# A change to a kernel

A Trainium2 kernel in raw Bass. Each change is traced through the code before it is run; then its result is given, and at the end why.

## The inputs

From the reference program:

~~~python
kernel_name = 'mk_hybrid_d1_jaxref_r8_9e6b59'
~~~

The reference program's inputs, by name, type and shape:

~~~text
L0_attn_a_x: float32 [8, 256, 256]
L0_attn_a_w_qkv: float32 [256, 768]
L0_attn_a_w_out: float32 [256, 256]
L0_attn_a_q_gain: float32 [16]
L0_attn_b_key: float32 [2, 256, 256]
L0_attn_b_value: float32 [2, 256, 256]
L0_attn_b_Wqkv: float32 [768, 256]
L0_attn_b_Wproj: float32 [256, 256]
L0_attn_b_bproj: float32 [256]
L0_ffn_router_w: float32 [256, 64]
L0_ffn_router_bias: float32 [64]
L0_ffn_wg: float32 [64, 256, 64]
L0_ffn_wu: float32 [64, 256, 64]
L0_ffn_wd: float32 [64, 64, 256]
L0_ffn_swg: float32 [2, 256, 256]
L0_ffn_swu: float32 [2, 256, 256]
L0_ffn_swd: float32 [2, 256, 256]
~~~

## The kernel

This version passes the check below. Parts that the changes do not touch are left out, as marked.

~~~python
from contextlib import ExitStack
import numpy as np
import concourse.bass as bass
from concourse import mybir
F32 = mybir.dt.float32
BF16 = mybir.dt.bfloat16
I32 = mybir.dt.int32
U32 = mybir.dt.uint32
ALU = mybir.AluOpType
ACT = mybir.ActivationFunctionType
AX = mybir.AxisListType
P = 128
B, S, D = 8, 256, 256
NT = B * S // P
TB = S // P
KC = D // P
H, HD = 16, 16
VW = 32
E, FF, K = 64, 64, 4
SH = 512
SC = SH // P
TERMS = [(0, 0), (0, 1), (1, 0), (1, 1), (0, 2), (2, 0)]
KR = len(TERMS) * HD
# ... lines 24 to 30 stand in the diff
    def __call__(self, run, count):
# ... lines 32 to 38 stand in the diff
        step(s, s % unroll, flags(s))
    with eng.Fori(0, loops) as i:
        for j in range(unroll):
            step(i * unroll + (first + j), (first + j) % unroll, [True] * (depth + 1))
    for s in range(first + loops * unroll, items + depth):
        step(s, s % unroll, flags(s))
def build(nc, t):
    with ExitStack() as ctx:
        def sb(name, shape, dt=F32):
            return ctx.enter_context(nc.sbuf_tensor(name, shape, dt))
        def signal(name, per_run=0):
            return Signal(ctx.enter_context(nc.semaphore(name)), per_run)
# ... lines 51 to 56 left out
        xn = sb("xn", [P, TB, D])
        xt = sb("xt", [P, KC, S])
        ident = sb("ident", [P, P])
        cb = sb("cb", [P, 2048 + 5 * P], BF16)
# ... lines 61 to 67 stand in the diff
        wv = [sb(f"wv{r}", [P, KC, D]) for r in range(2)]
        wo = [sb(f"wo{r}", [P, KC, D]) for r in range(2)]
        bproj = sb("bproj", [P, D])
        rw = sb("rw", [P, KC, E])
# ... lines 72 to 83 left out
        v_all = big[:, 0:NT * D].rearrange("p (i h d) -> p i h d", i=NT, h=H)
        xn_all = big[:, 0:NT * D].rearrange("p (i d) -> p i d", i=NT)
        xnt_all = big[:, NT * D:].rearrange("p (c n) -> p c n", c=KC)
        y_all = big[:, NT * D:].rearrange("p (i d) -> p i d", i=NT)
        arena = sb("arena", [P, 12288])
        qs = [arena[:, 4096 * i:4096 * i + 2048].bitcast(BF16).rearrange("p (h n) -> p h n", h=H) for i in range(3)]
# ... lines 90 to 102 stand in the diff
        gring = [arena[:, 7680 + 256 * i:7936 + 256 * i] for i in range(GRING)]
# ... lines 104 to 115 stand in the diff
        yrow = tmp[:, 5632:6144]
        yt = tmp[:, 6144:6656]
        ybuf = [arena[:, 512 * i:512 * i + 512] for i in range(2)]
# ... lines 119 to 139 left out
        base = tmp[:, 1856:1920]
        one64 = tmp[:, 1920:1984]
        cmp = tmp[:, 1984:2048]
# ... lines 143 to 148 stand in the diff
        cast_done, setup_done = signal("cast_done"), signal("setup_done")
        phase_end = signal("phase_end")
        stat_done = signal("stat_done")
        ve_ready, rstd_ready = signal("ve_ready", 2), signal("rstd_ready", 2)
        xn_ready, xT_done, xt_ready = signal("xn_ready", 16), signal("xT_done", 8), signal("xt_ready", 8)
# ... lines 154 to 160 stand in the diff
        stack_in = [signal(f"stack_in{i}", 16 * len(TERMS) * 2 * (3 if i < 2 else 2)) for i in range(3)]
        vb_ready, vpad = signal("vb_ready", 8), signal("vpad", 1)
        s1_done, mx_ready, mT_done = signal("s1_done", 128), signal("mx_ready", 128), signal("mT_done", 8)
        nm1_ready, rm_ready, nm2_ready, nm_ready = (signal(n, 8) for n in ("nm1_ready", "rm_ready", "nm2_ready", "nm_ready"))
        s2_done, exp_ready, pv_done = signal("s2_done", 128), signal("exp_ready", 128), signal("pv_done", 128)
# ... lines 166 to 173 left out
        zeroed, scattered = signal("zeroed"), signal("scattered", 16 * NT * K)
# ... lines 175 to 189 stand in the diff
        for r in range(2):
            CONSTS += [(wqk[r][:, :, :], f"wqk{r}"), (wv[r][:, :, :], f"wv{r}"), (wo[r][:, :, :], f"wo{r}")]
        x_tiles = t["x"].rearrange("b (t p) d -> p (b t) d", p=P)
        out_tiles = t["out"].rearrange("b (t p) d -> p (b t) d", p=P)
        parts = t["parts"]
        xd, yd = t["xd"], t["yd"]
        epsu = sb("epsu", [P, 1])[:, :]
# ... lines 197 to 203 left out
        def barrier(e, name):
            barriers[name] = barriers.get(name, 0) + 1
# ... lines 206 to 212 stand in the diff
        def _(sp):
            sp.dma_start(X[:, :, :], x_tiles).then_inc(x_in.sem, 16)
            for dst, name in CONSTS:
                sp.dma_start(dst, t[name]).then_inc(consts_in.sem, 16)
            sp.wait_ge(setup_done.sem, 1)
# ... lines 218 to 227 stand in the diff
                            src = parts[bass.ds(b, 1), term[side], side * D:(side + 1) * D, :].rearrange(
                                "a (h d) n -> d (a h) n", d=HD)
                            sp.dma_start(dst[HD * n:HD * n + HD, :, :], src).then_inc(stack_in[i].sem, 16)
                sp.wait_ge(*parts_stored(r, 16 * B))
                load_stack(0, 0)
                load_stack(1, 1)
                with sp.Fori(0, 2) as it:
                    for j in range(3):
                        b = it * 3 + (2 + j)
                        sp.wait_ge(*s2_done(r, (b - 2) * H + 1))
                        load_stack(b, (2 + j) % 3)
# ... lines 239 to 258 stand in the diff
                sp.wait_ge(tile_final.sem, NT + i + TB)
                sp.dma_start(out_tiles[:, i:i + TB, :], X[:, i:i + TB, :]).then_inc(stored.sem, 16)
            sp.wait_ge(stored.sem, 16 * NT // TB)
        @block.gpsimd
        def _(pool):
# ... lines 264 to 267 left out
                pool.tensor_tensor(rstd[:, :], ve[:, :], mhalf[:, :], ALU.pow).then_inc(rstd_ready.sem, 1)
            for r in range(2):
                rsqrt_variance(r, 1)
                pool.wait_ge(*v_out(r, 8))
                pool.wait_ge(*parts_stored(r, 128))
                for i in range(3):
                    pool.memset(vb[i][:, :, :, HD:HD + 1], 1.0)
                    pool.memset(vb[i][:, :, :, HD + 1:VW], 0.0).then_inc(vpad.sem, 1)
                pool.wait_ge(vpad.sem, 1 + 3 * (r + 1))
                def copy_v(b, i):
                    pool.tensor_copy(vb[i][:, :, :, 0:HD], v_all[:, bass.ds(b * TB, TB), :, :]).then_inc(vb_ready.sem, 1)
                copy_v(0, 0)
                copy_v(1, 1)
                with pool.Fori(0, 2) as it:
                    for j in range(3):
                        b = it * 3 + (2 + j)
                        pool.wait_ge(*pv_done(r, (b - 2) * H + 1))
# ... lines 285 to 295 left out
                with pool.Fori(0, B) as b:
                    pool.wait_ge(*rn_ready(r, 2 * b + 2))
                    pool.tensor_copy(xn_all[:, bass.ds(b * TB, TB), :], xn[:, :, :]).then_inc(rcopy_done.sem, 1)
                    pool.wait_ge(*rt_ready(r, b + 1))
                    pool.tensor_copy(xnt_all[:, :, bass.ds(b * S, S)], xt[:, :, :]).then_inc(rcopy_done.sem, 1)
                pool.wait_ge(zeroed.sem, 16)
                pool.wait_ge(*rcopy_done(r, 2 * B))
                for i in range(NT):
                    if i % 4 == 0:
                        pool.wait_ge(*slot_ready(r, i // 4 + 1))
# ... lines 306 to 320 stand in the diff
                        if n >= GRING:
                            pool.wait_ge(*g_used(r, n - GRING + 1))
                        pool.indirect_dma_start(gring[n % GRING], None, yd[:, :],
                                                bass.IndirectOffsetOnAxis(ap=slot[:, i, k:k + 1], axis=0)).then_inc(g_in[n % GRING].sem, 16)
        @block.tensor
        def _(pe):
            pe.wait_ge(consts_in.sem, 16 * len(CONSTS))
            pe.wait_ge(cast_done.sem, 1)
            for r in range(2):
                barrier(pe, "pe")
                def project_step(s, i, has):
                    if has[0]:
                        pe.wait_ge(*xn_ready(r, s * 2 + 2))
                        pe.wait_ge(*xt_ready(r, s))
                        for tt in range(TB):
                            for c in range(KC):
# ... lines 337 to 342 stand in the diff
                            for j in range(2):
                                col = side * D + j * P
                                for c in range(KC):
# ... lines 346 to 351 stand in the diff
                                mm = pe.matmul(ps[3][:, tt * D:(tt + 1) * D], xt[:, c, tt * P:(tt + 1) * P],
# ... lines 353 to 370 stand in the diff
                        n = 16 * len(TERMS) * 2
                        b3 = s // 3 if isinstance(s, int) else None
                        pe.wait_ge(*stack_in[i](r, n * (b3 + 1) if b3 is not None else stack_count(s, i, n)))
                    pe.wait_ge(*mx_ready(r, s * H + max(h - 1, 0)))
# ... lines 375 to 387 left out
                def probs(s, i, h):
# ... lines 389 to 393 left out
                    for kb in range(TB):
# ... lines 395 to 398 left out
                        mm = pe.matmul(out, esel[0:96, h, :], nm[0:96, q0:S], start=False, stop=not causal(r))
                        if causal(r):
                            mm = pe.matmul(bank[:, kb * S:kb * S + P], identb, mask_t, start=False, stop=True)
                    mm.then_inc(s2_done.sem, 1)
                def weigh(s, i, h):
# ... lines 404 to 410 left out
                    for kb in range(TB):
                        q0 = kb * P if causal(r) else 0
                        mm = pe.matmul(bank[32 * j:32 * j + VW, q0:S], vb[i][:, kb, h, :],
# ... lines 414 to 477 left out
                def route_step(s, i, has):
                    if has[0]:
                        pe.wait_ge(*rn_ready(r, s * 2 + 2))
                        pe.wait_ge(*rt_ready(r, s))
                        for tt in range(TB):
                            for c in range(KC):
                                mm = pe.transpose(ps[0][:, c * S + tt * P:c * S + tt * P + P],
# ... lines 485 to 489 left out
                        for tt in range(TB):
                            for c in range(KC):
                                mm = pe.matmul(ps[1 + i][:, tt * E:(tt + 1) * E], xt[:, c, tt * P:(tt + 1) * P],
# ... lines 493 to 510 left out
                def shared_step(s, i, has):
                    for half in range(2):
                        if has[0]:
                            pe.wait_ge(*sg_ready(r, s * 2 + half if half == 0 else s * 2))
                            for w, bank in ((swg, ps[half]), (swu, ps[2 + half])):
                                for j in range(2):
                                    ch = half * 2 + j
                                    for c in range(KC):
                                        mm = pe.matmul(bank[:, j * S:(j + 1) * S], w[:, c, ch * P:(ch + 1) * P],
                                                       xnt_all[:, c, bass.ds(s * S, S)], start=(c == 0), stop=(c == KC - 1))
                            mm.then_inc(gu_done.sem, 1)
                    if has[1]:
                        pe.wait_ge(*sg_ready(r, s * 2))
                        pe.wait_ge(*sx_added(r, s - 1))
                        for tt in range(TB):
                            for ch in range(SC):
                                mm = pe.matmul(ps[4][:, tt * D:(tt + 1) * D], sg[1 - i][:, ch, tt * P:(tt + 1) * P],
                                               swd[:, ch, :], start=(ch == 0), stop=(ch == SC - 1))
                        mm.then_inc(sd_done.sem, 1)
                pipeline(pe, B, 1, 2, shared_step)
                barrier(pe, "pe")
# ... lines 532 to 541 stand in the diff
                        pe.wait_ge(*w_in[i1](r, ring_count(j, i1)))
                        pe.wait_ge(*ext_ready(r, j + 1))
                        pe.wait_ge(*eh_ready(r, j - 1 if not isinstance(j, int) or j else 0))
                        for c in range(KC):
# ... lines 546 to 568 stand in the diff
                return act.activation(dst, src, ACT.Copy)
            act.wait_ge(setup_done.sem, 2)
# ... lines 571 to 606 stand in the diff
                        for h in range(H):
                            b = s - 1
                            act.wait_ge(*s2_done(r, b * H + h + 1))
                            act.wait_ge(*pv_done(r, b * H + max(h - 3, 0)))
# ... lines 611 to 648 left out
                def shared_step(s, i, has):
                    if has[0]:
                        for half in range(2):
                            act.wait_ge(*gu_done(r, s * 2 + half + 1))
# ... lines 653 to 655 left out
                pipeline(act, B, 1, 2, shared_step)
                barrier(act, "act")
                def expert_step(s, i, has):
# ... lines 659 to 676 stand in the diff
            dve.memset(epsu, EPS_UNIT).then_inc(setup_done.sem, 1)
            dve.wait_ge(consts_in.sem, 16 * len(CONSTS))
            dve.tensor_copy(cb[:, :], cload).then_inc(cast_done.sem, 1)
# ... lines 680 to 691 left out
            def normalise(b, done):
                for tt in range(TB):
                    at = bass.ds(b * TB + tt, 1)
                    dve.tensor_scalar(xn[:, tt, :], X[:, at, :].rearrange("p a d -> p (a d)"),
                                      mv[:, at, 0:1].rearrange("p a o -> p (a o)"), rstd[:, at],
                                      ALU.subtract, ALU.mult).then_inc(done.sem, 1)
            for r in range(2):
                barrier(dve, "dve")
                make_rstd(r, 1)
# ... lines 701 to 742 stand in the diff
                def group(s, g):
# ... lines 744 to 749 left out
                    dve.reciprocal(rs3, o4[:, :, :, HD:HD + 1]).then_inc(rs_ready.sem, 1)
# ... lines 751 to 913 left out
                def shared_step(s, i, has):
# ... lines 915 to 926 left out
                    if has[1]:
                        dve.wait_ge(*sd_done(r, s))
                        xb = X[:, bass.ds((s - 1) * TB, TB), :]
                        dve.tensor_tensor(xb, xb, ps[4][:, :].rearrange("p (t d) -> p t d", t=TB), ALU.add).then_inc(sx_added.sem, 1)
                pipeline(dve, B, 1, 2, shared_step)
                barrier(dve, "dve")
                def expert_step(s, i, has):
                    if has[1]:
                        j, i1 = s - 1, (i - 1) % ERING
                        dve.wait_ge(*eth_ready(r, j + 1))
# ... lines 937 to 958 stand in the diff
                        dve.wait_ge(*g_in[n % GRING](r, 16 * (n // GRING + 1)))
                        if k:
                            dve.wait_ge(*g_used(r, n))
                        dve.scalar_tensor_tensor(out=X[:, i, :], in0=gring[n % GRING], scalar=comb[:, i, k:k + 1],
                                                 in1=X[:, i, :], op0=ALU.mult, op1=ALU.add).then_inc(g_used.sem, 1)
                    dve.wait_ge(*g_used(r, i * K + K))
# ... lines 965 to 970 left out
def constants():
    eye = np.eye(P, dtype=np.float32)
    cload = np.zeros((P, 2048 + 5 * P), np.float32)
    sel = cload[:, 0:2048].reshape(P, H, P)
    for part in range(3):
        for h in range(H):
            sel[32 * part + h, h, :] = 1.0
    row, col = np.arange(P)[:, None], np.arange(P)[None, :]
    for i, m in enumerate((eye, np.where(col > row, -1e30, 0.0), np.where(row > col, -1e30, 0.0), row < col, np.ones((P, P)))):
        cload[:, 2048 + i * P:2048 + (i + 1) * P] = m
    half = HD // 2
    rotm = np.zeros((P, P), np.float32)
    for m in range(P):
        rotm[m + half if m % HD < half else m - half, m] = -1.0 if m % HD < half else 1.0
    inv = np.float32(10000.0) ** (-np.arange(half, dtype=np.float32) / np.float32(half))
# ... lines 986 to 992 stand in the diff
def layout(v):
    g = {k: np.asarray(a) for k, a in v.items()}
    a = dict(constants())
# ... lines 996 to 1012 left out
def kernel(**inputs):
# ... lines 1014 to 1019 left out
    t["parts"] = nc.dram_tensor("parts", (B, 3, 2 * D, S), BF16, kind="Internal").ap()
    t["xd"] = nc.dram_tensor("xd", (SLOTS, D), F32, kind="Internal").ap()
    t["yd"] = nc.dram_tensor("yd", (SLOTS, D), F32, kind="Internal").ap()
# ... lines 1023 to 1025 left out
~~~

## The check

Each version is built for the chip and then run in the instruction-level simulator with its race detector on. The run must end, and the outputs must be finite and agree with the reference within bounds. A version can fail by a data race, a semaphore race, a deadlock, NaN or inf, wrong values, a read of memory that it has not written, or a refusal by the build. The simulator fills memory that was never written with NaN and refuses most reads of bytes that still belong to an earlier tile.

## Change 1, to the kernel above

~~~diff
--- before.py
+++ after.py
@@ -24,7 +24,7 @@
 NTILE = B * S * K // P + E
 SLOTS = NTILE * P
 EPS_LN, EPS_UNIT = 1e-5, 1e-6
-GRING, ERING, YRING = 8, 8, 4
+GRING, ERING = 8, 8
 class Signal:
     def __init__(self, sem, per_run):
         self.sem, self.per_run = sem, per_run
@@ -32,7 +32,7 @@
         value = count + run * self.per_run
         return self.sem, (max(value, 0) if isinstance(value, int) else value)
 def pipeline(eng, items, depth, unroll, step):
-    first = 8 if depth > 1 else depth + 1
+    first = 2 * depth
     loops = (items - first) // unroll
     flags = lambda s: [0 <= s - d < items for d in range(depth + 1)]
     for s in range(first):
@@ -61,7 +61,8 @@
         esel = cb[:, 0:2048].rearrange("p (h k) -> p h k", h=H)
         identb, mask_s, mask_t, ltri, onesb = (cb[:, 2048 + i * P:2048 + (i + 1) * P] for i in range(5))
         rotm = sb("rotm", [P, P])
-        blk = sb("blk", [P, P])
+        headsum = sb("headsum", [P, 32])
+        headsel = sb("headsel", [P, 2 * KC, P])
         cs = sb("cs", [P, 2, S])
         gain = sb("gain", [P, KC])
         wqk = [sb(f"wqk{r}", [P, KC, 2 * D]) for r in range(2)]
@@ -90,13 +91,8 @@
         ks = [arena[:, 4096 * i + 2048:4096 * i + 4096].bitcast(BF16).rearrange("p (h n) -> p h n", h=H) for i in range(3)]
         cload = arena[:, 0:2048 + 5 * P]
         wring = [arena[:, 384 * i:384 * i + 384] for i in range(ERING)]
-        xring = [arena[:, 3072 + 256 * i:3328 + 256 * i] for i in range(ERING)]
-        yring = [arena[:, 5120 + 256 * i:5376 + 256 * i] for i in range(YRING)]
-        xdt = [arena[:, 6144 + 256 * i:6400 + 256 * i].rearrange("p (c n) -> p c n", c=KC) for i in range(2)]
-        eth = [arena[:, 6656 + 64 * i:6720 + 64 * i] for i in range(2)]
-        eg = [arena[:, 6784 + 64 * i:6848 + 64 * i] for i in range(2)]
-        eh = [arena[:, 6912 + 128 * i:7040 + 128 * i] for i in range(2)]
-        eht = [arena[:, 7168 + 128 * i:7296 + 128 * i] for i in range(2)]
+        xpair = [arena[:, 3072 + 512 * i:3584 + 512 * i].rearrange("p (t d) -> p t d", t=2) for i in range(ERING // 2)]
+        ypair = [arena[:, 5120 + 512 * i:5632 + 512 * i].rearrange("p (t d) -> p t d", t=2) for i in range(ERING // 2)]
         sth = arena[:, 7680:8704]
         sga = arena[:, 8704:9728]
         sg = [arena[:, 9728 + 1024 * i:10752 + 1024 * i].rearrange("p (c n) -> p c n", c=SC) for i in range(2)]
@@ -104,12 +100,12 @@
         tmp = sb("tmp", [P, 8192])
         qr = [tmp[:, 0:1024], tmp[:, 1024:2048]]
         sq = tmp[:, 2048:3072]
-        nrm = tmp[:, 3072:4096]
-        rinv = tmp[:, 4096:5120]
-        qf = tmp[:, 5120:6144]
-        res = tmp[:, 6144:7168]
-        rt = tmp[:, 7168:7680]
-        pt = sb("pt", [P, 3, 4 * S], BF16)
+        nrm = tmp[:, 3072:3328]
+        rinv = tmp[:, 3328:3584]
+        qf = [tmp[:, 3584:4608], tmp[:, 4608:5632]]
+        res = tmp[:, 5632:6656]
+        rt = tmp[:, 6656:7168]
+        pt = [arena[:, 8192 + 1536 * i:9728 + 1536 * i].bitcast(BF16).rearrange("p (s n) -> p s n", s=3) for i in range(2)]
         prob = [tmp[:, 512 * i:512 * i + 512] for i in range(4)]
         vb = [tmp[:, 2048 + 1024 * i:3072 + 1024 * i].rearrange("p (t h w) -> p t h w", t=TB, h=H) for i in range(3)]
         ot = [tmp[:, 5120 + 256 * i:5376 + 256 * i] for i in range(2)]
@@ -143,6 +139,11 @@
         tef = tmp[:, 2048:2049]
         slotf = tmp[:, 2052:2068]
         slotmap = tmp[:, 4096:5120]
+        xdt = [tmp[:, 5120 + 256 * i:5376 + 256 * i].rearrange("p (c n) -> p c n", c=KC) for i in range(2)]
+        eth = [tmp[:, 5632 + 64 * i:5696 + 64 * i] for i in range(2)]
+        eg = [tmp[:, 5760 + 64 * i:5824 + 64 * i] for i in range(2)]
+        eh = [tmp[:, 5888 + 128 * i:6016 + 128 * i] for i in range(4)]
+        eht = [tmp[:, 6400 + 128 * i:6528 + 128 * i] for i in range(2)]
         zero = sb("zero", [P, D])
         ps = [ctx.enter_context(nc.psum_tensor(f"ps{i}", [P, 512], F32)) for i in range(8)]
         consts_in, x_in = signal("consts_in"), signal("x_in")
@@ -154,7 +155,7 @@
         qk_done, qk_raw = signal("qk_done", 16), signal("qk_raw", 16)
         v_done, v_out = signal("v_done", 8), signal("v_out", 8)
         sq_ready, ss_done, nrm_ready = signal("sq_ready"), signal("ss_done"), signal("nrm_ready")
-        rinv_ready, qn_ready, rot_done = signal("rinv_ready"), signal("qn_ready"), signal("rot_done")
+        rinv_ready, spread_done, qn_ready, rot_done = signal("rinv_ready"), signal("spread_done"), signal("qn_ready"), signal("rot_done")
         rope_ready, qf_ready = signal("rope_ready"), signal("qf_ready")
         p1_ready, res_ready, p2_ready, p3_ready = (signal(n, 8) for n in ("p1_ready", "res_ready", "p2_ready", "p3_ready"))
         parts_stored = signal("parts_stored", 128)
@@ -175,15 +176,15 @@
         gu_done, sth_ready, sga_ready, sg_ready = signal("gu_done", 16), signal("sth_ready", 16), signal("sga_ready", 16), signal("sg_ready", 16)
         sd_done, sx_added = signal("sd_done", 8), signal("sx_added", 8)
         w_in = [signal(f"w_in{i}", 16 * NTILE // ERING) for i in range(ERING)]
-        xd_in = [signal(f"xd_in{i}", 16 * NTILE // ERING) for i in range(ERING)]
-        y_out = [signal(f"y_out{i}", 16 * NTILE // YRING) for i in range(YRING)]
+        xd_in = [signal(f"xd_in{i}", 16 * NTILE // ERING) for i in range(ERING // 2)]
+        y_out = [signal(f"y_out{i}", 16 * NTILE // ERING) for i in range(ERING // 2)]
         eT_done, ext_ready, egu_done, eth_ready = (signal(n, NTILE) for n in ("eT_done", "ext_ready", "egu_done", "eth_ready"))
         eg_ready, eh_ready, hT_done, eht_ready = (signal(n, NTILE) for n in ("eg_ready", "eh_ready", "hT_done", "eht_ready"))
         ed_done, ya_ready, yv_ready = (signal(n, NTILE) for n in ("ed_done", "ya_ready", "yv_ready"))
         g_in = [signal(f"g_in{i}", 16 * NT * K // GRING) for i in range(GRING)]
         g_used = signal("g_used", NT * K)
         tile_final, stored = signal("tile_final", NT), signal("stored")
-        CONSTS = [(cload, "cload"), (ident[:, :], "ident"), (rotm[:, :], "rotm"), (blk[:, :], "blk"),
+        CONSTS = [(cload, "cload"), (ident[:, :], "ident"), (rotm[:, :], "rotm"), (headsum[:, :], "headsum"), (headsel[:, :, :], "headsel"),
                   (cs[:, :, :], "cs"), (gain[:, :], "gain"), (bproj[:, :], "bproj"), (rw[:, :, :], "rw"),
                   (rb[:, :], "rb"), (iot[:, :], "iot"), (jcol[:, :], "jcol"), (swg[:, :, :], "swg"),
                   (swu[:, :, :], "swu"), (swd[:, :, :], "swd")]
@@ -206,7 +207,9 @@
             e.drain().then_inc(phase_end.sem, 1)
             e.wait_ge(phase_end.sem, 3 * barriers[name])
         def stored_count(j, i):
-            return 16 * max(j // YRING, 0) if isinstance(j, int) else (j - i) * (16 // YRING)
+            return 16 * max(j // ERING, 0) if isinstance(j, int) else (j - i) * (16 // ERING)
+        def down_bank(i, half):
+            return ps[((5, 6), (7, 1))[i % 2][half]]
         def causal(r):
             return r == 0
         @block.sync
@@ -218,10 +221,12 @@
             zsrc = zero[:, :].rearrange("p (a d) -> p a d", a=1).broadcast_to([P, NTILE, D])
             sp.dma_start(xd.rearrange("(p a) d -> p a d", a=NTILE), zsrc).then_inc(zeroed.sem, 16)
             for r in range(2):
-                with sp.Fori(0, B) as b:
-                    sp.wait_ge(*p3_ready(r, b + 1))
-                    sp.dma_start(parts[bass.ds(b, 1)].rearrange("a s (c p) n -> p (a s) c n", p=P),
-                                 pt[:, :, :].rearrange("p s (c n) -> p s c n", c=4)).then_inc(parts_stored.sem, 16)
+                with sp.Fori(0, B // 2) as it:
+                    for j in range(2):
+                        b = it * 2 + j
+                        sp.wait_ge(*p3_ready(r, b + 1))
+                        sp.dma_start(parts[bass.ds(b, 1)].rearrange("a s (c p) n -> p (a s) c n", p=P),
+                                     pt[j].rearrange("p s (c n) -> p s c n", c=4)).then_inc(parts_stored.sem, 16)
                 def load_stack(b, i):
                     for side, dst in ((0, qs[i]), (1, ks[i])):
                         for n, term in enumerate(TERMS):
@@ -239,20 +244,12 @@
                 def load_weights(j, i):
                     ev = sp.value_load(te[0:1, bass.ds(j, 1)], min_val=0, max_val=E - 1)
                     sp.dma_start(wring[i], t["we"][bass.ds(ev, 1)].rearrange("a p n -> p (a n)")).then_inc(w_in[i].sem, 16)
-                def load_rows(j, i):
-                    sp.dma_start(xring[i], xd[bass.ds(j * P, P), :]).then_inc(xd_in[i].sem, 16)
                 sp.wait_ge(*te_ready(r, 1))
                 for j in range(ERING):
                     load_weights(j, j)
-                sp.wait_ge(*scattered(r, 16 * NT * K))
-                sp.wait_ge(zeroed.sem, 16)
-                for j in range(ERING):
-                    load_rows(j, j)
                 with sp.Fori(0, NTILE // ERING - 1) as it:
                     for i in range(ERING):
                         j = it * ERING + (ERING + i)
-                        sp.wait_ge(*eT_done(r, j - (ERING - 1)))
-                        load_rows(j, i)
                         sp.wait_ge(*ed_done(r, j - (ERING - 1)))
                         load_weights(j, i)
             for i in range(0, NT, TB):
@@ -306,15 +303,26 @@
                     for k in range(K):
                         pool.indirect_dma_start(xd[:, :], bass.IndirectOffsetOnAxis(ap=slot[:, i, k:k + 1], axis=0),
                                                 xn_all[:, i, :], None).then_inc(scattered.sem, 16)
-                def store_tile(j, i):
-                    pool.wait_ge(*ya_ready(r, j + 1))
-                    pool.wait_ge(*yv_ready(r, j + 1))
-                    pool.dma_start(yd[bass.ds(j * P, P), :], yring[i]).then_inc(y_out[i].sem, 16)
-                with pool.Fori(0, NTILE // YRING) as it:
-                    for i in range(YRING):
-                        store_tile(it * YRING + i, i)
-                for i in range(YRING):
-                    pool.wait_ge(*y_out[i](r, 16 * NTILE // YRING))
+                PAIRS, PR = NTILE // 2, ERING // 2
+                def load_rows(q, i):
+                    pool.dma_start(xpair[i], xd[bass.ds(q * 2 * P, 2 * P), :].rearrange("(t p) d -> p t d", p=P)).then_inc(xd_in[i].sem, 16)
+                def store_results(q, i):
+                    pool.wait_ge(*ya_ready(r, q * 2 + 2))
+                    pool.wait_ge(*yv_ready(r, q * 2 + 2))
+                    pool.dma_start(yd[bass.ds(q * 2 * P, 2 * P), :].rearrange("(t p) d -> p t d", p=P), ypair[i]).then_inc(y_out[i].sem, 16)
+                pool.wait_ge(*scattered(r, 16 * NT * K))
+                for q in range(PR):
+                    load_rows(q, q)
+                with pool.Fori(0, PAIRS // PR - 1) as it:
+                    for i in range(PR):
+                        q = it * PR + i
+                        pool.wait_ge(*eT_done(r, q * 2 + 2))
+                        load_rows(q + PR, i)
+                        store_results(q, i)
+                for i in range(PR):
+                    store_results(PAIRS - PR + i, i)
+                for i in range(ERING // 2):
+                    pool.wait_ge(*y_out[i](r, 16 * NTILE // ERING))
                 for i in range(NT):
                     for k in range(K):
                         n = i * K + k
@@ -337,6 +345,14 @@
                                 mm = pe.transpose(ps[0][:, c * S + tt * P:c * S + tt * P + P],
                                                   xn[:, tt, c * P:(c + 1) * P], ident[:, :])
                         mm.then_inc(xT_done.sem, 1)
+                    if has[1] and r == 0:
+                        pe.wait_ge(sq_ready.sem, s)
+                        pe.wait_ge(nrm_ready.sem, s - 1)
+                        for c in range(2 * KC):
+                            mm = pe.matmul(ps[4][32 * c:32 * c + 32, 0:S], headsum[:, :], sq[:, c * S:(c + 1) * S],
+                                           start=True, stop=True)
+                        mm.then_inc(ss_done.sem, 1)
+                    if has[0]:
                         pe.wait_ge(*xt_ready(r, s + 1))
                         for side in range(2):
                             pe.wait_ge(*qk_raw(r, s * 2))
@@ -346,6 +362,14 @@
                                     mm = pe.matmul(ps[1 + side][:, j * S:(j + 1) * S], wqk[r][:, c, col:col + P],
                                                    xt[:, c, :], start=(c == 0), stop=(c == KC - 1))
                             mm.then_inc(qk_done.sem, 1)
+                    if has[1] and r == 0:
+                        pe.wait_ge(rinv_ready.sem, s)
+                        pe.wait_ge(qn_ready.sem, (s - 1) * 3)
+                        for c in range(2 * KC):
+                            mm = pe.matmul(ps[5 + c // 2 * 2][:, c % 2 * S:c % 2 * S + S], headsel[:, c, :], rinv,
+                                           start=True, stop=True)
+                        mm.then_inc(spread_done.sem, 1)
+                    if has[0]:
                         pe.wait_ge(*v_out(r, s))
                         for tt in range(TB):
                             for c in range(KC):
@@ -353,18 +377,13 @@
                                                wv[r][:, c, :], start=(c == 0), stop=(c == KC - 1))
                         mm.then_inc(v_done.sem, 1)
                     if has[1] and r == 0:
-                        pe.wait_ge(sq_ready.sem, s)
-                        for side in range(2):
-                            pe.wait_ge(nrm_ready.sem, (s - 1) * 2)
-                            pe.matmul(ps[4 + side][:, :], blk[:, :], sq[:, side * 512:(side + 1) * 512],
-                                      start=True, stop=True).then_inc(ss_done.sem, 1)
                         pe.wait_ge(qn_ready.sem, s * 3)
                         pe.wait_ge(rope_ready.sem, (s - 1) * 2)
                         for side in range(2):
                             mm = pe.matmul(ps[6][:, side * S:(side + 1) * S], rotm[:, :],
-                                           qf[:, side * 512:side * 512 + S], start=True, stop=True)
+                                           qf[1 - i][:, side * 512:side * 512 + S], start=True, stop=True)
                         mm.then_inc(rot_done.sem, 1)
-                pipeline(pe, B, 1, 2, project_step)
+                pipeline(pe, B, 2 - r, 2, project_step)
                 barrier(pe, "pe")
                 def scores(s, i, h):
                     if h == 0:
@@ -532,10 +551,10 @@
                 def expert_step(s, i, has):
                     if has[0]:
                         j = s
-                        pe.wait_ge(*xd_in[i](r, ring_count(j, i)))
-                        pe.wait_ge(*ext_ready(r, j - 1 if not isinstance(j, int) or j else 0))
+                        pe.wait_ge(*xd_in[i // 2](r, ring_count(j, i)))
+                        pe.wait_ge(*ext_ready(r, j))
                         for c in range(KC):
-                            mm = pe.transpose(ps[i % 2][:, c * P:(c + 1) * P], xring[i][:, c * P:(c + 1) * P], ident[:, :])
+                            mm = pe.transpose(ps[0][:, c * P:(c + 1) * P], xpair[i // 2][:, i % 2, c * P:(c + 1) * P], ident[:, :])
                         mm.then_inc(eT_done.sem, 1)
                     if has[1]:
                         j, i1 = s - 1, (i - 1) % ERING
@@ -546,23 +565,23 @@
                             mm = pe.matmul(ps[2 + i1 % 2][:, 0:2 * FF], xdt[i1 % 2][:, c, :], wring[i1][:, c * 128:(c + 1) * 128],
                                            start=(c == 0), stop=(c == KC - 1))
                         mm.then_inc(egu_done.sem, 1)
-                    if has[2]:
-                        j, i2 = s - 2, (i - 2) % ERING
+                    if has[3]:
+                        j, i3 = s - 3, (i - 3) % ERING
                         pe.wait_ge(*eh_ready(r, j + 1))
                         pe.wait_ge(*eht_ready(r, j))
-                        pe.transpose(ps[4][:, 0:P], eh[i2 % 2], ident[:, :]).then_inc(hT_done.sem, 1)
-                    if has[3]:
-                        j, i3 = s - 3, (i - 3) % ERING
+                        pe.transpose(ps[4][:, 0:P], eh[i3 % 4], ident[:, :]).then_inc(hT_done.sem, 1)
+                    if has[4]:
+                        j, i4 = s - 4, (i - 4) % ERING
                         pe.wait_ge(*eht_ready(r, j + 1))
-                        pe.wait_ge(*ya_ready(r, j))
-                        pe.wait_ge(*yv_ready(r, j))
+                        pe.wait_ge(*ya_ready(r, j - 1 if not isinstance(j, int) or j else 0))
+                        pe.wait_ge(*yv_ready(r, j - 1 if not isinstance(j, int) or j else 0))
                         for half in range(2):
-                            mm = pe.matmul(ps[5 + half][:, 0:P], eht[i3 % 2][64 * half:64 * half + 64, :],
-                                           wring[i3][64 * half:64 * half + 64, 256:384], start=True, stop=True)
+                            mm = pe.matmul(down_bank(i4, half)[:, 0:P], eht[i4 % 2][64 * half:64 * half + 64, :],
+                                           wring[i4][64 * half:64 * half + 64, 256:384], start=True, stop=True)
                         mm.then_inc(ed_done.sem, 1)
                 def ring_count(j, i):
                     return 16 * (j // ERING + 1) if isinstance(j, int) else (j - i + ERING) * (16 // ERING)
-                pipeline(pe, NTILE, 3, ERING, expert_step)
+                pipeline(pe, NTILE, 4, ERING, expert_step)
         @block.scalar
         def _(act):
             def copy(dst, src):
@@ -571,36 +590,45 @@
             for r in range(2):
                 barrier(act, "act")
                 def project_step(s, i, has):
+                    last = 2 - r
                     if has[0]:
                         act.wait_ge(*xT_done(r, s + 1))
                         act.wait_ge(*v_done(r, s))
                         copy(xt[:, :, :].rearrange("p c n -> p (c n)"), ps[0][:, :]).then_inc(xt_ready.sem, 1)
+                    if has[1] and r == 0:
+                        act.wait_ge(rinv_ready.sem, s - 1)
+                        act.wait_ge(ss_done.sem, s)
+                        act.activation(nrm, ps[4][:, 0:S], ACT.Sqrt, bias=epsu).then_inc(nrm_ready.sem, 1)
+                    if has[last]:
+                        n = s - last
+                        src, part = (qf[i], pt[i]) if r == 0 else (qr[1 - i], pt[1 - i])
                         if r == 0:
-                            act.wait_ge(qn_ready.sem, max((s - 1) * 3, 0) if isinstance(s, int) else (s - 1) * 3)
+                            act.wait_ge(qf_ready.sem, n + 1)
                         else:
-                            act.wait_ge(*res_ready(r, s - 1))
+                            act.wait_ge(*qk_raw(r, s * 2))
+                        act.wait_ge(*parts_stored(r, before(n, 16)))
+                        copy(part[:, 0, :], src).then_inc(p1_ready.sem, 1)
+                    if has[0]:
+                        if r == 0:
+                            act.wait_ge(qn_ready.sem, before(s, 3))
+                        else:
+                            act.wait_ge(*res_ready(r, before(s, 1)))
                         for side in range(2):
                             act.wait_ge(*qk_done(r, s * 2 + side + 1))
                             act.activation(qr[i][:, side * 512:(side + 1) * 512], ps[1 + side][:, :], ACT.Copy,
                                            scale=HD ** -0.5 if r == 1 and side == 0 else 1.0).then_inc(qk_raw.sem, 1)
-                    if has[1]:
-                        raw = qr[1 - i]
-                        act.wait_ge(*qk_raw(r, s * 2))
                         if r == 0:
-                            act.wait_ge(ss_done.sem, (s - 1) * 2)
-                            act.activation(sq, raw, ACT.Square).then_inc(sq_ready.sem, 1)
-                            act.wait_ge(rinv_ready.sem, s - 1)
-                            for side in range(2):
-                                act.wait_ge(ss_done.sem, s * 2 - 1 + side)
-                                act.activation(nrm[:, side * 512:(side + 1) * 512], ps[4 + side][:, :], ACT.Sqrt,
-                                               bias=epsu).then_inc(nrm_ready.sem, 1)
-                            act.wait_ge(qf_ready.sem, s)
-                        act.wait_ge(*parts_stored(r, (s - 1) * 16))
-                        src = qf if r == 0 else raw
-                        copy(pt[:, 0, :], src).then_inc(p1_ready.sem, 1)
-                        act.wait_ge(*res_ready(r, s))
-                        copy(pt[:, 1, :], res).then_inc(p2_ready.sem, 1)
-                pipeline(act, B, 1, 2, project_step)
+                            act.wait_ge(*qk_raw(r, s * 2 + 2))
+                            act.wait_ge(ss_done.sem, s)
+                            act.activation(sq, qr[i], ACT.Square).then_inc(sq_ready.sem, 1)
+                        act.wait_ge(*v_done(r, s + 1))
+                        copy(v_all[:, bass.ds(s * TB, TB), :, :].rearrange("p t h d -> p (t h d)"), ps[3][:, :]).then_inc(v_out.sem, 1)
+                    if has[last]:
+                        act.wait_ge(*res_ready(r, n + 1))
+                        copy(part[:, 1, :], res).then_inc(p2_ready.sem, 1)
+                def before(n, per):
+                    return max((n - 1) * per, 0) if isinstance(n, int) else (n - 1) * per
+                pipeline(act, B, 2 - r, 2, project_step)
                 barrier(act, "act")
                 def attend_step(s, i, has):
                     if has[1]:
@@ -659,18 +687,18 @@
                     if has[0]:
                         act.wait_ge(*eT_done(r, s + 1))
                         act.wait_ge(*egu_done(r, s - 1 if not isinstance(s, int) or s else 0))
-                        copy(xdt[i % 2].rearrange("p c n -> p (c n)"), ps[i % 2][:, 0:D]).then_inc(ext_ready.sem, 1)
+                        copy(xdt[i % 2].rearrange("p c n -> p (c n)"), ps[0][:, 0:D]).then_inc(ext_ready.sem, 1)
                     if has[1]:
                         j, i1 = s - 1, (i - 1) % ERING
                         act.wait_ge(*egu_done(r, j + 1))
                         act.wait_ge(*eg_ready(r, j - 1 if not isinstance(j, int) or j else 0))
                         act.activation(eth[i1 % 2], ps[2 + i1 % 2][:, 0:FF], ACT.Tanh, scale=0.5).then_inc(eth_ready.sem, 1)
-                    if has[3]:
-                        j, i3 = s - 3, (i - 3) % ERING
+                    if has[4]:
+                        j, i4 = s - 4, (i - 4) % ERING
                         act.wait_ge(*ed_done(r, j + 1))
-                        act.wait_ge(*y_out[i3 % YRING](r, stored_count(j, i3 % YRING)))
-                        copy(yring[i3 % YRING][:, 0:P], ps[5][:, 0:P]).then_inc(ya_ready.sem, 1)
-                pipeline(act, NTILE, 3, ERING, expert_step)
+                        act.wait_ge(*y_out[i4 // 2](r, stored_count(j, i4)))
+                        copy(ypair[i4 // 2][:, i4 % 2, 0:P], down_bank(i4, 0)[:, 0:P]).then_inc(ya_ready.sem, 1)
+                pipeline(act, NTILE, 4, ERING, expert_step)
         @block.vector
         def _(dve):
             dve.memset(zero[:, :], 0.0).then_inc(setup_done.sem, 1)
@@ -701,42 +729,42 @@
                 if r == 0:
                     dve.wait_ge(consts_in.sem, 16 * len(CONSTS))
                 def project_step(s, i, has):
+                    last = 2 - r
                     if has[0]:
                         dve.wait_ge(*xT_done(r, s))
                         normalise(s, xn_ready)
-                    if has[1]:
-                        src = qf if r == 0 else qr[1 - i]
-                        if r == 0:
-                            raw = qr[1 - i]
-                            dve.wait_ge(nrm_ready.sem, s * 2)
-                            dve.reciprocal(rinv, nrm).then_inc(rinv_ready.sem, 1)
-                            dve.wait_ge(rinv_ready.sem, s)
-                            dve.wait_ge(*p1_ready(r, s - 1))
-                            for c in range(KC):
-                                dve.scalar_tensor_tensor(out=qf[:, c * S:(c + 1) * S], in0=raw[:, c * S:(c + 1) * S],
-                                                         scalar=gain[:, c:c + 1], in1=rinv[:, c * S:(c + 1) * S],
-                                                         op0=ALU.mult, op1=ALU.mult).then_inc(qn_ready.sem, 1)
-                            dve.tensor_tensor(qf[:, 512:1024], raw[:, 512:1024], rinv[:, 512:1024], ALU.mult).then_inc(qn_ready.sem, 1)
-                            roped = qf.rearrange("p (a n) -> p a n", a=2)[:, :, 0:S]
-                            cos = cs[:, 0:1, :].broadcast_to([P, 2, S])
-                            sin = cs[:, 1:2, :].broadcast_to([P, 2, S])
-                            rt2 = rt.rearrange("p (a n) -> p a n", a=2)
-                            dve.wait_ge(rot_done.sem, s)
-                            dve.tensor_tensor(rt2, ps[6][:, :].rearrange("p (a n) -> p a n", a=2), sin, ALU.mult).then_inc(rope_ready.sem, 1)
-                            dve.wait_ge(qn_ready.sem, s * 3)
-                            dve.tensor_tensor(roped, roped, cos, ALU.mult).then_inc(rope_ready.sem, 1)
-                            dve.wait_ge(rope_ready.sem, s * 2)
-                            dve.tensor_tensor(roped, roped, rt2, ALU.add).then_inc(qf_ready.sem, 1)
-                        dve.wait_ge(*p1_ready(r, s))
-                        dve.wait_ge(*p2_ready(r, s - 1))
-                        dve.tensor_tensor(res, src, pt[:, 0, :], ALU.subtract).then_inc(res_ready.sem, 1)
-                        dve.wait_ge(*p2_ready(r, s))
-                        dve.tensor_tensor(pt[:, 2, :], res, pt[:, 1, :], ALU.subtract).then_inc(p3_ready.sem, 1)
-                    if has[0]:
-                        dve.wait_ge(*v_done(r, s + 1))
-                        dve.tensor_copy(v_all[:, bass.ds(s * TB, TB), :, :],
-                                        ps[3][:, :].rearrange("p (t h d) -> p t h d", t=TB, h=H)).then_inc(v_out.sem, 1)
-                pipeline(dve, B, 1, 2, project_step)
+                    if r == 0 and has[2]:
+                        roped = qf[i].rearrange("p (a n) -> p a n", a=2)[:, :, 0:S]
+                        cos = cs[:, 0:1, :].broadcast_to([P, 2, S])
+                        sin = cs[:, 1:2, :].broadcast_to([P, 2, S])
+                        rt2 = rt.rearrange("p (a n) -> p a n", a=2)
+                        dve.wait_ge(rot_done.sem, s - 1)
+                        dve.tensor_tensor(rt2, ps[6][:, :].rearrange("p (a n) -> p a n", a=2), sin, ALU.mult).then_inc(rope_ready.sem, 1)
+                        dve.tensor_tensor(roped, roped, cos, ALU.mult).then_inc(rope_ready.sem, 1)
+                        dve.wait_ge(rope_ready.sem, (s - 1) * 2)
+                        dve.tensor_tensor(roped, roped, rt2, ALU.add).then_inc(qf_ready.sem, 1)
+                    if has[1] and r == 0:
+                        dve.wait_ge(nrm_ready.sem, s)
+                        dve.wait_ge(spread_done.sem, s - 1)
+                        dve.reciprocal(rinv, nrm).then_inc(rinv_ready.sem, 1)
+                    if has[last]:
+                        n = s - last
+                        src, part = (qf[i], pt[i]) if r == 0 else (qr[1 - i], pt[1 - i])
+                        dve.wait_ge(*p1_ready(r, n + 1))
+                        dve.wait_ge(*p2_ready(r, n))
+                        dve.tensor_tensor(res, src, part[:, 0, :], ALU.subtract).then_inc(res_ready.sem, 1)
+                    if has[1] and r == 0:
+                        raw, q = qr[1 - i], qf[1 - i]
+                        dve.wait_ge(spread_done.sem, s)
+                        for c in range(KC):
+                            dve.scalar_tensor_tensor(out=q[:, c * S:(c + 1) * S], in0=raw[:, c * S:(c + 1) * S],
+                                                     scalar=gain[:, c:c + 1], in1=ps[5][:, c * S:(c + 1) * S],
+                                                     op0=ALU.mult, op1=ALU.mult).then_inc(qn_ready.sem, 1)
+                        dve.tensor_tensor(q[:, 512:1024], raw[:, 512:1024], ps[7][:, :], ALU.mult).then_inc(qn_ready.sem, 1)
+                    if has[last]:
+                        dve.wait_ge(*p2_ready(r, n + 1))
+                        dve.tensor_tensor(part[:, 2, :], res, part[:, 1, :], ALU.subtract).then_inc(p3_ready.sem, 1)
+                pipeline(dve, B, 2 - r, 2, project_step)
                 barrier(dve, "dve")
                 dve.memset(nm, 0.0).then_inc(nm_zero.sem, 1)
                 dve.wait_ge(nm_zero.sem, r + 1)
@@ -937,22 +965,22 @@
                         dve.scalar_tensor_tensor(out=eg[i1 % 2], in0=eth[i1 % 2], scalar=1.0, in1=ps[2 + i1 % 2][:, 0:FF],
                                                  op0=ALU.add, op1=ALU.mult).then_inc(eg_ready.sem, 1)
                         dve.wait_ge(*eg_ready(r, j + 1))
-                        dve.wait_ge(*hT_done(r, j - 1 if not isinstance(j, int) or j else 0))
-                        dve.scalar_tensor_tensor(out=eh[i1 % 2].rearrange("p (a f) -> p a f", a=2),
+                        dve.wait_ge(*hT_done(r, j - 3 if not isinstance(j, int) or j > 3 else 0))
+                        dve.scalar_tensor_tensor(out=eh[i1 % 4].rearrange("p (a f) -> p a f", a=2),
                                                  in0=eg[i1 % 2].rearrange("p (a f) -> p a f", a=1).broadcast_to([P, 2, FF]), scalar=0.5,
                                                  in1=ps[2 + i1 % 2][:, FF:2 * FF].rearrange("p (a f) -> p a f", a=1).broadcast_to([P, 2, FF]),
                                                  op0=ALU.mult, op1=ALU.mult).then_inc(eh_ready.sem, 1)
-                    if has[2]:
-                        j, i2 = s - 2, (i - 2) % ERING
+                    if has[3]:
+                        j, i3 = s - 3, (i - 3) % ERING
                         dve.wait_ge(*hT_done(r, j + 1))
                         dve.wait_ge(*ed_done(r, j - 1 if not isinstance(j, int) or j else 0))
-                        dve.tensor_copy(eht[i2 % 2], ps[4][:, 0:P]).then_inc(eht_ready.sem, 1)
-                    if has[3]:
-                        j, i3 = s - 3, (i - 3) % ERING
+                        dve.tensor_copy(eht[i3 % 2], ps[4][:, 0:P]).then_inc(eht_ready.sem, 1)
+                    if has[4]:
+                        j, i4 = s - 4, (i - 4) % ERING
                         dve.wait_ge(*ed_done(r, j + 1))
-                        dve.wait_ge(*y_out[i3 % YRING](r, stored_count(j, i3 % YRING)))
-                        dve.tensor_copy(yring[i3 % YRING][:, P:D], ps[6][:, 0:P]).then_inc(yv_ready.sem, 1)
-                pipeline(dve, NTILE, 3, ERING, expert_step)
+                        dve.wait_ge(*y_out[i4 // 2](r, stored_count(j, i4)))
+                        dve.tensor_copy(ypair[i4 // 2][:, i4 % 2, P:D], down_bank(i4, 1)[:, 0:P]).then_inc(yv_ready.sem, 1)
+                pipeline(dve, NTILE, 4, ERING, expert_step)
                 for i in range(NT):
                     for k in range(K):
                         n = i * K + k
@@ -986,7 +1014,12 @@
     theta = (np.arange(S, dtype=np.float32)[:, None] * inv[None, :]).astype(np.float32)
     cs = np.stack([np.cos(theta), np.sin(theta)]).astype(np.float32)
     cs = np.ascontiguousarray(cs[:, :, np.arange(P) % half].transpose(2, 0, 1))
-    return dict(cload=cload, ident=eye, rotm=rotm, cs=cs, blk=(row // HD == col // HD).astype(np.float32),
+    headsum = np.zeros((P, 32), np.float32)
+    headsum[np.arange(P), np.arange(P) // HD] = 1.0
+    headsel = np.zeros((P, 2 * KC, P), np.float32)
+    for c in range(2 * KC):
+        headsel[32 * c + np.arange(P) // HD, c, np.arange(P)] = 1.0
+    return dict(cload=cload, ident=eye, rotm=rotm, cs=cs, headsum=headsum, headsel=headsel,
                 iot=np.tile(np.arange(E, dtype=np.float32), (P, 1)), jcol=np.arange(P, dtype=np.float32)[:, None])
 def chunked(w):
     return w.reshape(-1, P, w.shape[1]).transpose(1, 0, 2)
~~~

### Trace

1. Hunks in order.
- `GRING, ERING = 8, 8`; YRING goes. `pipeline` takes `first = 2 * depth`.
- `blk` becomes `headsum` [128,32] and `headsel` [128,4,128].
- `xring`/`yring` become `xpair`/`ypair` in the arena. `xdt`, `eth`, `eg`, `eh` (now four) and `eht` move to `tmp`.
- `nrm` and `rinv` shrink to 256 columns, `qf` doubles, and `pt` becomes two arena buffers.
- Signals: `spread_done` is new; `xd_in` and `y_out` have four semaphores each; `parts_stored` is untouched.
- SP stores `pt[j]` in a loop unrolled by two and loses the row loads. Pool loads and stores tile pairs.
- PE/ACT/DVE `project_step` has depth 2 for r=0 and 1 for r=1. `expert_step` has depth 4, with banks from `down_bank`.
- `constants` builds the two new matrices.

2. Trip counts. Project r=0: first=4, loops=(8-4)//2=2, so steps 4..7 run in the loop and 8, 9 in the tail. r=1: first=2, loops=3, tail 8. Expert: NTILE=64+64=128, first=8, loops=15, tail 128..131. Every item is covered. Depth-1 pipelines keep first=2.

3. Does the new layout fit and stay disjoint? `blk` (512 B) and `pt` (6144 B) leave; 128+2048 B arrive, so SBUF use falls. `xpair` is arena 3072:5120, `ypair` 5120:7168, `gring` from 7680. `pt` is 8192:9728 and 9728:11264, over `qs[2]`/`ks[2]`. Slot 2 is loaded only after `parts_stored(r, 16 * B)`, when all eight stores are counted. In run 1, `pt` also lies over `gring` and `sg`, but `barrier(act, "act")` waits for the drained DVE and PE. The move of `xdt` and others to tmp 5120:6656 overlaps `yrow`/`yt`; the use of those names is in omitted lines and is not guessed at.

4. Norm arithmetic. `headsum` puts eight head sums into rows 32c..32c+7 of `ps[4]`; the other 24 rows of each quadrant get 0. `nrm` there is sqrt(1e-6), `rinv` is 1000, and `headsel` is 0 on those rows: finite, with no contribution. Spread for c=0,1 lands in `ps[5]` and c=2,3 in `ps[7]`, in disjoint columns with nothing accumulating. Each DVE multiply has one PSUM input, which is legal.

5. Project handshakes, r=0, step s. `ps[4]` reuse is held by `nrm_ready` s-1, `ps[5]`/`ps[7]` by `qn_ready` (s-1)*3, and `rinv` by `spread_done` s-1. `sq` is overwritten only after `ss_done` s. The rope's dropped `qn_ready` wait is covered: `rot_done` s-1 follows PE's wait on `qn_ready`. `qf[1 - i]` for tile s-1 replaces tile s-3, whose ACT read is closed by the DVE's earlier `p1_ready` wait. Is there a cycle? The order xT, ss, nrm, rinv, qk, spread, qn, rot can be walked at s=1, 5 and 8, and each wait is met by the same or an earlier step.

6. `pt` reuse. ACT, for tile n: `act.wait_ge(*parts_stored(r, before(n, 16)))`, that is 16*(n-1). The intent is that stores 0..n-2 have landed, so `pt[n % 2]` is free. SP: `sp.wait_ge(*p3_ready(r, b + 1))`, then `sp.dma_start(...).then_inc(parts_stored.sem, 16)`. SP waits for nothing about an earlier store.

Can two stores be in flight at ACT's wait? Take n=2, at step 4. The wait value is 16. Store 0 is issued after the DVE's `p3_ready` 1 in step 2, store 1 after `p3_ready` 2 in step 3. ACT first waits `qf_ready` 3, which the DVE raises in step 4, after its step 3 instructions. So store 1 may already be issued, while no line so far has required store 0 to be complete. Both raise the one semaphore by 16.

7. Does the shared queue order them? The Trainium skill's DMA page says that a DMA's 16 comes from engines that finish independently, that completion is not FIFO per issuing engine, and that two in-flight DMAs on one semaphore let a wait for the first pass on the second's early increments. Here, ten from store 0 plus six from store 1 meet 16 while store 0 still reads `pt[0]`. ACT then runs `copy(part[:, 0, :], src)` into `pt[0]`.

Is there another closing wait? The DVE's p3 write depends on `p1_ready`/`p2_ready`, which descend from this same ACT wait. The next total on `parts_stored`, 128, is after the phase. Nothing closes it. For n=3 the value is 32 with stores 1 and 2 possibly open; the later steps repeat this to n=7 (96). For r=1, n=s-1 and the value 16*(n-1) has the same shape: `p3_ready` n is raised in the step before tile n's `p3_ready`, and SP may have two stores open.

The old wait was 16*(s-1) for tile s-1 with one `pt`: all issued stores, hence unambiguous. The new wait asks for one fewer than may have been issued.

8. Expert rings. Pair q uses slot q%4; tile j waits `xd_in[i // 2]` at 16*(j//8+1). For symbolic j=8, i=0 the value is (8-0+8)*2=32, the second load. Can two loads of one slot overlap? The second waits `eT_done` 2q+2, which follows PE's wait for the first, so each semaphore has one load in flight. `y_out`: tile 8 waits (8-0)*2=16 on slot 0, and ACT cannot feed the next store of that slot before that. Per-slot semaphores keep this clear of step 7's defect.

9. Expert order and banks. `ps[0]` waits `ext_ready` j. The down banks alternate (5,6) and (7,1), and `ya_ready`/`yv_ready` j-1 free tile j-2. `eh` slot j%4 waits `hT_done` j-3, which is tile j-4. `eht` waits `ed_done` j-1. Pool at iteration q: `eT_done` 2q+2, load q+4, store q. PE at step 2p needs load p, whose issue needs tile 2p-9's result from step 2p-5; no cycle. The last four stores follow the loop, and 16*128/8=256 matches 16 stores per slot. `xd` loads follow the full `scattered` count, with `zeroed` already waited for by Pool.

10. Weighing. Shapes, space, values and progress hold in the printed lines. The one open place is `parts_stored`: `pt` was doubled, but a single counter serves both buffers and an intermediate count is waited on. It is reached first at tile 2 of run 0, and is present on the dependency graph whatever the timing. The overwrite of `pt` under a live store is its consequence, but the ambiguous wait comes first. The forecast is a semaphore race on `parts_stored`.

Verdict before the run: it fails with a semaphore race (chance of passing: 14 in 100).

### Result

The version failed with a semaphore race.

~~~text
SemaphoreRace: Activation (I-7070) waits for semaphore $128 parts_stored >= 16, which can be met by SP (I-90) (incremented it to 16) and also by SP (I-98) (incremented it to 32): on hardware the wait may pass after either.
~~~

## Trying a fix

Steps 6 and 7 found this. The Activation wait for `parts_stored` >= 16 is the one for tile 2. SP's I-90 is store 0, which brings the count to 16, and SP's I-98 is store 1, which brings it to 32. Each `pt` buffer needs its own count.

~~~diff
--- before.py
+++ after.py
@@ -159,5 +159,5 @@
         rope_ready, qf_ready = signal("rope_ready"), signal("qf_ready")
         p1_ready, res_ready, p2_ready, p3_ready = (signal(n, 8) for n in ("p1_ready", "res_ready", "p2_ready", "p3_ready"))
-        parts_stored = signal("parts_stored", 128)
+        parts_stored = [signal(f"parts_stored{i}", 64) for i in range(2)]
         stack_in = [signal(f"stack_in{i}", 16 * len(TERMS) * 2 * (3 if i < 2 else 2)) for i in range(3)]
         vb_ready, vpad = signal("vb_ready", 8), signal("vpad", 1)
@@ -227,5 +227,5 @@
                         sp.wait_ge(*p3_ready(r, b + 1))
                         sp.dma_start(parts[bass.ds(b, 1)].rearrange("a s (c p) n -> p (a s) c n", p=P),
-                                     pt[j].rearrange("p s (c n) -> p s c n", c=4)).then_inc(parts_stored.sem, 16)
+                                     pt[j].rearrange("p s (c n) -> p s c n", c=4)).then_inc(parts_stored[j].sem, 16)
                 def load_stack(b, i):
                     for side, dst in ((0, qs[i]), (1, ks[i])):
@@ -234,5 +234,6 @@
                                 "a (h d) n -> d (a h) n", d=HD)
                             sp.dma_start(dst[HD * n:HD * n + HD, :, :], src).then_inc(stack_in[i].sem, 16)
-                sp.wait_ge(*parts_stored(r, 16 * B))
+                for i in range(2):
+                    sp.wait_ge(*parts_stored[i](r, 8 * B))
                 load_stack(0, 0)
                 load_stack(1, 1)
@@ -267,5 +268,6 @@
                 rsqrt_variance(r, 1)
                 pool.wait_ge(*v_out(r, 8))
-                pool.wait_ge(*parts_stored(r, 128))
+                for i in range(2):
+                    pool.wait_ge(*parts_stored[i](r, 64))
                 for i in range(3):
                     pool.memset(vb[i][:, :, :, HD:HD + 1], 1.0)
@@ -607,5 +609,5 @@
                         else:
                             act.wait_ge(*qk_raw(r, s * 2))
-                        act.wait_ge(*parts_stored(r, before(n, 16)))
+                        act.wait_ge(*parts_stored[(i + r) % 2](r, (n - (i + r) % 2) * 8))
                         copy(part[:, 0, :], src).then_inc(p1_ready.sem, 1)
                     if has[0]:
~~~

Tile n now waits for 8*(n - n%2) on its own buffer's semaphore: 0, 0, 16, 16 up to 48. The next store of that buffer needs `p3_ready` of tile n, which follows this wait, so one store per semaphore is open. Four stores give 64 a run, as SP and Pool await. One semaphore is added. The slot index (i + r) % 2 matches `pt[i]` and `pt[1 - i]`. The risk is a later fault or an unprinted use of the old name. Chance of passing: 77 in 100.

The patched version failed with a data race.

~~~text
RaceCondition: Single-core race (core 0)
WRITE(tmp) without proper synchronization with prior op READ(tmp) which is DVE instruction #1402, but this WRITE is only synchronized with DVE instructions through #1401.
Prior Instruction I-10745 : DVE TensorTensor wait:S[p2_ready]>=R[DVE_tmp_10698] out=[dt.bfloat16@arena_set+18432:[[24576, 128], [1, 1024]]] in=[dt.float32@tmp_set+5632:[[8192, 128], [1, 1024]], dt.bfloat16@arena_set+17408:[[24576, 128], [1, 1024]]] op=AluOpType.subtract  update:S[p3_ready]++1
Current Instruction I-10750 : DVE TensorTensor wait:S[p2_ready]>=15 out=[dt.float32@tmp_set+5632:[[8192, 128], [1, 1024]]] in=[dt.float32@tmp_set+1024:[[8192, 128], [1, 1024]], dt.bfloat16@arena_set+19456:[[24576, 128], [1, 1024]]] op=AluOpType.subtract  update:S[res_ready]++1
~~~

### A second try, on top of the first

The `parts_stored` race is gone, and a race that it hid now shows. Prior I-10745 is the DVE's p3 for tile 6 of run 1: it reads `res` (tmp 5632) and writes `pt[0]`. Current I-10750, in tail step 8, overwrites `res` for tile 7; its `p2_ready` >= 15 is 8 + 7. That `p2_ready` follows ACT's read of `res`, not the DVE's own. The old ACT wait on all earlier stores passed p3's completion on through `p1_ready`. Change 1 let tile 7 skip store 6, and the first patch kept that. In loop steps `normalise`, then PE and ACT, carry p3's completion back; step 8 has no `normalise`. Run 0 has the rope's `rope_ready` wait in between. The `res` write has to wait for p3 of the tile before: `p3_ready` n. A wait on the DVE leaves both `pt` buffers in use.

~~~diff
--- before.py
+++ after.py
@@ -755,4 +755,5 @@
                         dve.wait_ge(*p1_ready(r, n + 1))
                         dve.wait_ge(*p2_ready(r, n))
+                        dve.wait_ge(*p3_ready(r, n))
                         dve.tensor_tensor(res, src, part[:, 0, :], ALU.subtract).then_inc(res_ready.sem, 1)
                     if has[1] and r == 0:
~~~

At tile 7 of run 1 the wait is `p3_ready` >= 15, raised by I-10745 itself, so `res` is read before it is overwritten. At tile 0 the value is 8*r, already met. The DVE raised each counted step earlier in its own order, so no deadlock arises, and the next increment comes after the wait. Run 0 is past all its phases without a fault, and few steps of run 1 differ from it; the remaining risk lies in later phases and in values. Chance of passing: 86 in 100.

The patched version passed the check.

The run confirms the two waits together; it was not run on a chip. The separate semaphores cure the store race and keep both `pt` buffers and overlapping stores. The `p3_ready` wait closes the `res` hazard, but stands at every tile, although by the second try's own account the loop steps and run 0 were already ordered. It gives up no part of the change.

## Why change 1 failed

The deciding rule comes from the message and the Trainium skill's DMA page: with two DMAs in flight on one semaphore, an intermediate count does not prove that the first has finished. Before the change, ACT waited for every store issued so far, so the count had one meaning.

A second rule comes from the second message: the check wants a wait, direct or passed through other engines, or an explicit drain between a read by one DVE instruction and a later DVE write of the same bytes; their order in the code is not enough. The old ACT wait supplied it, because a completed store implies that the tile's p3 had finished.

A chip could be harmed by the first fault: the DMA's engines finish independently, so store 0 might still read `pt[0]` while ACT overwrites it (not run). For the second fault the message shows only that the check asks for the wait; whether a chip could let the later DVE write overtake the earlier DVE read is not shown here.

The trace in hindsight. The forecast of the trace was right, and steps 6 and 7 decided it. Recounted, its waits run 16 for n=2, 32 for n=3 and 96 for n=7, as written.

One gap: no step tests `res`. Steps 6 and 7 look for waits that close the reuse of `pt`, but not for other orderings that the stricter wait carried. Step 10 is therefore false where it calls `parts_stored` the one open place. The second run shows that this absence alone fails the check once the first race is gone, at the last tile of run 1.

Step 3 leaves `yrow`/`yt` to omitted lines. The patched version passed with that layout unchanged, so that doubt is settled for the simulator.

To carry over. When a buffer filled or drained by DMA is doubled and its reuse wait is relaxed by one transfer, check whether two transfers can be open on one semaphore; if so, keep an intermediate count from being met by the later one, for instance by a semaphore for each buffer with one transfer open on it, and look for orderings that the stricter wait carried, between two instructions of one engine too.
